# A change to a kernel

A Trainium2 kernel in raw Bass. Each change is traced through the code before it is run; then its result is given, and at the end why.

## The inputs

The reference program's inputs, by name, type and shape:

~~~text
x: float32 [32, 32, 128]
cond_1024: float32 [32, 128]
L0_cond_Wx: float32 [128, 128]
L0_cond_Wh: float32 [128, 128]
L0_cond_b: float32 [128]
L0_ffn_norm_scale: float32 [128]
L0_ffn_wg: float32 [128, 16]
L0_ffn_bg: float32 [16]
L0_ffn_w1: float32 [16, 128, 256]
L0_ffn_b1: float32 [16, 256]
L0_ffn_w2: float32 [16, 128, 128]
L0_ffn_b2: float32 [16, 128]
~~~

## The kernel

This version passes the check below.

~~~python
import concourse.bass as bass
from concourse import mybir
from contextlib import ExitStack
def adaln_rnn_moe_kernel(nc, wx_x, small, bg, w1, w2, b2, out):
    F32 = mybir.dt.float32
    F32R = mybir.dt.float32r
    U32 = mybir.dt.uint32
    ALU = mybir.AluOpType
    ACT = mybir.ActivationFunctionType
    AX = mybir.AxisListType
    H, E, _, I = w1.shape
    D = wx_x.shape[0]
    NTOK = wx_x.shape[1] - H
    N, T = 32, NTOK // 32
    P = 128
    W = 512
    K = 4
    LIMIT, EPS = 7.0, 1e-05
    TL = P // N
    NT = NTOK // P
    NG = 4
    EG = E // NG
    NP = E // 2
    CHUNKS = [2, 2, 4]
    NC = len(CHUNKS)
    TILE0 = [sum(CHUNKS[:c]) for c in range(NC + 1)]
    EXPERTS = [W // (n * P) for n in CHUNKS]
    UNIT0 = [sum(E // r for r in EXPERTS[:c]) for c in range(NC + 1)]
    NU = UNIT0[NC]
    GAP = 1
    WARM, WARM_START, WARM_MORE = 512, 6, 3
    LAG = 6
    POOL_LAG = 3
    ACT_DEPTH, SUM_DEPTH = 8, 6
    GROUP0 = list(range(CHUNKS[0])) + list(range(CHUNKS[0], NT + 1, 2))
    W1_SHARED = 3
    XW_AT = [0, 3, 0, 1, 2, 1, 2, 3]
    XW_GAP = {1: 5, 2: 6, 3: 7, 4: 3, 6: 4}
    NQ = NT // 2
    PW = 2 * P
    FIRST = UNIT0[NC - 1]
    SPLIT = [u for u in range(FIRST + 2, NU - 4) if u % 4]
    SPLIT_RUNS = [[u for u in SPLIT if u // 4 == k] for k in sorted({u // 4 for u in SPLIT})]
    W2_HIGH, W2_LOW = [13, 14, 17], [16, 17, 18]
    SPLIT_DEPTH = 3
    DVE_PRODUCT = list(range(FIRST + 4, NU, 2))
    STEP_SLOTS = 2
    W1_AT = TL + 1
    HEAD = TL * CHUNKS[0]
    STATS = [None] + [(TL * 2 * (q + 1) - 1 - HEAD) // STEP_SLOTS + 1 for q in range(1, NQ)]
    RSTD = [None] + [v + 1 for v in STATS[1:]]
    GATES = [0] + [v + 2 for v in STATS[1:]]
    GATES_T = [v + 1 for v in GATES[:-1]] + [None]
    LAST_T = GATES[-1] + 2
    ADD_H = 3
    GATE_HALF = [2, 0, 1, 2]
    GATE_GROUPS = 4
    EQ = E // GATE_GROUPS
    GR = 5 * E
    LOW_AT = 32
    ctx = ExitStack()
    with ctx:
        def sb(name, shape, dt=F32):
            return ctx.enter_context(nc.sbuf_tensor(name, shape, dt))
        def pb(name):
            return ctx.enter_context(nc.psum_tensor(name, [P, W], F32))
        def sem(name):
            return ctx.enter_context(nc.semaphore(name))
        wx_x_sb = sb("wx_x_sb", [D, H + NT * P])
        wx_sb, xT = wx_x_sb[:, 0:H], wx_x_sb[:, H:H + NT * P]
        SM = small.shape[1]
        small_h = sb("small_h", [P, SM + T * N])
        wh_sb = small_h[:, 0:H]
        b_col = small_h[:, H:H + 2]
        b1_sb = small_h[:, H + 2:H + 2 + 2 * E]
        wg_sb = small_h[:, H + 2 + 2 * E:H + 2 + 3 * E]
        hT = small_h[:, SM - N:SM + T * N]
        bg_sb = sb("bg_sb", [P, E])
        b2_sb = sb("b2_sb", [GR, H])
        b2_w = sb("b2_w", [GR, H], F32R)
        w1_sb = sb("w1_sb", [H, E, 2, I])
        w2_sb = sb("w2_sb", [P, E, H])
        warm = nc.const_aps.tensor(1.0, [P, WARM], mybir.dt.bfloat16)
        ident = sb("ident", [P, P])
        zeros = sb("zeros", [P, P])
        ones = sb("ones", [P, 1])
        neg_half = sb("neg_half", [P, 1])
        euler = sb("euler", [P, 2, K - 1])
        limit_col = sb("limit_col", [P, 1])
        iota_e = sb("iota_e", [P, E])
        wg_scaled = sb("wg_scaled", [H, E])
        lim_b1a = sb("lim_b1a", [P, E])
        one_b1b = sb("one_b1b", [P, E])
        w1_hi = sb("w1_hi", [H, E, 2, P], F32R)
        w1_lo = sb("w1_lo", [H, E, 2, P], F32R)
        sq = sb("sq", [H, NT * P])
        xn = sb("xn", [H, NT * P])
        xn_hi = sb("xn_hi", [H, NT * P], F32R)
        xn_lo = sb("xn_lo", [H, NT * P], F32R)
        meansq = sb("meansq", [P, NT])
        rstd = sb("rstd", [P, NT])
        raw = sb("raw", [P, NT, E])
        logits = sb("logits", [P, NT, E])
        top = sb("top", [P, NT, 8])
        top_i = sb("top_i", [P, NT, 8], U32)
        top_f = sb("top_f", [P, NT, K])
        diff = sb("diff", [P, NT, K])
        expo = sb("expo", [P, NT, K])
        den = sb("den", [P, NT])
        inv = sb("inv", [P, NT])
        hot = sb("hot", [P, NT, E, K])
        gate_sum = sb("gate_sum", [P, NT, E])
        gates_w = sb("gates_w", [P, NT, 6 * E])
        gT = sb("gT", [E, NT * P])
        gS = sb("gS", [GR, NT * P], F32R)
        gate_rows = nc.dram_tensor("gate_rows", [NQ, E, PW], F32)
        gate_cols = sb("gate_cols", [P, 3, E, PW])
        lin = sb("lin", [P, 2, W])
        act = sb("act", [P, ACT_DEPTH, W])
        actg = sb("actg", [P, SUM_DEPTH, W])
        act_hi = sb("act_hi", [P, SPLIT_DEPTH, W], F32R)
        act_lo = sb("act_lo", [P, SPLIT_DEPTH, W], F32R)
        w2_hi = sb("w2_hi", [P, len(SPLIT), H], F32R)
        w2_lo = sb("w2_lo", [P, len(SPLIT), H], F32R)
        yT = sb("yT", [P, NT * P])
        psA = [pb("psA0"), pb("psA1")]
        psB = [pb("psB0"), pb("psB1")]
        psX, psY, psR, psM = pb("psX"), pb("psY"), pb("psR"), pb("psM")
        wx_x0_loaded = sem("wx_x0_loaded")
        small_loaded = sem("small_loaded")
        x1_loaded = sem("x1_loaded")
        x_loaded = sem("x_loaded")
        bg_loaded = sem("bg_loaded")
        b2_loaded = sem("b2_loaded")
        w1_loaded = [sem(f"w1_loaded{g}") for g in range(NG)]
        w2_loaded = [sem(f"w2_loaded{g}") for g in range(NG)]
        ident_ready = sem("ident_ready")
        consts_ready = sem("consts_ready")
        b1_ready = sem("b1_ready")
        wg_ready = sem("wg_ready")
        w1_ready = sem("w1_ready")
        w1_half_ready = sem("w1_half_ready")
        w1_hi_ready = sem("w1_hi_ready")
        m_mm = sem("m_mm")
        sum1_mm = sem("sum1_mm")
        raw_mm = sem("raw_mm")
        raw_read = sem("raw_read")
        m_read = sem("m_read")
        step_mm = sem("step_mm")
        step_done = sem("step_done")
        sq_ready = sem("sq_ready")
        mean_ready = sem("mean_ready")
        xh_ready = sem("xh_ready")
        rstd_ready = sem("rstd_ready")
        xn_hi_ready = sem("xn_hi_ready")
        xn_ready = sem("xn_ready")
        top_ready = sem("top_ready")
        index_ready = sem("index_ready")
        hot_ready = sem("hot_ready")
        inv_ready = sem("inv_ready")
        scale_done = sem("scale_done")
        rows_written = sem("rows_written")
        cols_loaded = [[sem(f"cols_loaded{q}_{k}") for k in range(GATE_GROUPS)] for q in range(NQ)]
        gates_mm = sem("gates_mm")
        gT_ready = sem("gT_ready")
        gS_high = sem("gS_high")
        gS_ready = sem("gS_ready")
        b2_ready = sem("b2_ready")
        a_mm = sem("a_mm")
        b_mm = sem("b_mm")
        y_mm = sem("y_mm")
        y_done = sem("y_done")
        relu_done = sem("relu_done")
        swish_done = sem("swish_done")
        lin_done = sem("lin_done")
        act_done = sem("act_done")
        actg_done = sem("actg_done")
        actg_tail = sem("actg_tail")
        actg_dve = sem("actg_dve")
        act_hi_ready = sem("act_hi_ready")
        act_lo_ready = sem("act_lo_ready")
        w2_hi_ready = sem("w2_hi_ready")
        w2_lo_ready = sem("w2_lo_ready")
        yT_ready = sem("yT_ready")
        stored = sem("stored")
        dve_chain = sem("dve_chain")
        pool_chain = sem("pool_chain")
        block = ctx.enter_context(nc.Block())
        def cols(c):
            return slice(TILE0[c] * P, TILE0[c + 1] * P)
        def tiles(c):
            return slice(TILE0[c], TILE0[c + 1])
        def group_tiles(g):
            return range(GROUP0[g], GROUP0[g + 1])
        def group_cols(g, at=0):
            return slice(at + GROUP0[g] * P, at + GROUP0[g + 1] * P)
        def last_group(c):
            return GROUP0.index(TILE0[c + 1]) - 1
        def pair_tiles(q):
            return range(2 * q, 2 * q + 2)
        def pair_group(q):
            return GROUP0.index(2 * q + 2) - 1
        def first_pair(c):
            return TILE0[c] // 2
        def unit(u):
            c = max(k for k in range(NC) if UNIT0[k] <= u)
            return c, (u - UNIT0[c]) * EXPERTS[c], EXPERTS[c]
        def part(c, k):
            return slice(k * CHUNKS[c] * P, (k + 1) * CHUNKS[c] * P)
        def width(u):
            c, e0, r = unit(u)
            return r * CHUNKS[c] * P
        def pieces(u):
            h = W // 2
            return [slice(0, h), slice(h, W)] if u == NU - 1 else [slice(0, width(u))]
        def w2_run(i):
            run = SPLIT_RUNS[i]
            k = SPLIT.index(run[0])
            return slice(k, k + len(run)), slice(run[0] - FIRST, run[-1] + 1 - FIRST)
        def split_slot(u):
            return u + LAG - (1 if u < NU - LAG else 2)
        def wait_product(eng, u):
            if u in DVE_PRODUCT:
                eng.wait_ge(actg_dve, DVE_PRODUCT.index(u) + 1)
            else:
                eng.wait_ge(actg_done, u + 1 - len([b for b in DVE_PRODUCT if b < u]))
        def y_bank(c):
            return psY if c == 0 else psR
        def y_end(k):
            o = [slice(0, PW), slice(PW, W)][k]
            return o, (psM if k else psY)[:, 0:o.stop - o.start]
        def gate_block(u, o):
            c, e0, r = unit(u)
            k = GATE_HALF[first_pair(c)]
            if r > 1:
                return gate_cols[:, k, e0:e0 + r, :]
            return gate_cols[:, k + o.start // PW:k + o.stop // PW, e0, :]
        def by_pair(t):
            return t.rearrange("p (r n) -> p r n", n=PW)
        def gates_here(eng, u):
            c, e0, r = unit(u)
            for q in range(first_pair(c), first_pair(c + 1)):
                for k in range(e0 // EQ, (e0 + r - 1) // EQ + 1):
                    eng.wait_ge(cols_loaded[q][k], 16)
        def w1_low_count(p, a):
            return p + 1 if p < W1_SHARED else 2 * p - W1_SHARED + a + 1
        def steps_at(u, slot):
            t = HEAD + STEP_SLOTS * u + slot
            return [t] if slot < STEP_SLOTS and t < T else []
        def xw_cols(j, n):
            k = XW_AT[j]
            return (psX if j == 1 else psY if j in (0, 3, 4) else psR)[:, k * P:(k + n) * P]
        def step_psum(t):
            k = t % TL
            return xw_cols(t // TL, 1)[:, k * N:(k + 1) * N]
        def at(table, v):
            return [k for k, w in enumerate(table) if w is not None and w == v]
        def psM_turn(what):
            order = [("stats", 0), ("rstd", 0), ("rstd", 1)]
            later = []
            for q in range(1, NQ):
                g = pair_group(q)
                later += [(STATS[q], 1, ("stats", g)), (RSTD[q], 2, ("rstd", g))]
            order += [k[2] for k in sorted(later, key=lambda k: k[:2])]
            return order.index(what) + 1
        def store(eng, o, ps=slice(0, P)):
            eng.dma_start(out[ps, o], yT[ps, o]).then_inc(stored, 16)
        @block.sync
        def _(sp):
            sp.dma_start(wx_x_sb[:, 0:H + P], wx_x[:, 0:H + P]).then_inc(wx_x0_loaded, 16)
            sp.dma_start(wx_x_sb[:, H + P:H + 3 * P], wx_x[:, H + P:H + 3 * P]).then_inc(x1_loaded, 16)
            sp.dma_start(wx_x_sb[:, H + 3 * P:], wx_x[:, H + 3 * P:]).then_inc(x_loaded, 16)
            for g in range(NG):
                ge = slice(g * EG, (g + 1) * EG)
                sp.dma_start(w1_sb[:, ge, :, :], w1[:, ge, :, :]).then_inc(w1_loaded[g], 16)
                if g == 1:
                    sp.dma_start(bg_sb[:, :], bg.partition_broadcast(P)).then_inc(bg_loaded, 16)
            for g in range(NG):
                ge = slice(g * EG, (g + 1) * EG)
                sp.dma_start(w2_sb[:, ge, :], w2[:, ge, :]).then_inc(w2_loaded[g], 16)
            def spread_gates(q):
                qc = slice(q * PW, (q + 1) * PW)
                sp.wait_ge(gT_ready, q + 1)
                sp.dma_start(gate_rows[q, :, :], gT[:, qc]).then_inc(rows_written, 16)
                sp.wait_ge(rows_written, 16 * (q + 1))
                if GATE_HALF[q] in GATE_HALF[:q]:
                    sp.wait_ge(actg_done, UNIT0[1])
                for k in range(GATE_GROUPS):
                    es = slice(k * EQ, (k + 1) * EQ)
                    sp.dma_start(gate_cols[:, GATE_HALF[q], es, :],
                                 gate_rows[q, es, :].partition_broadcast(P)).then_inc(cols_loaded[q][k], 16)
            for q in range(NQ):
                spread_gates(q)
            for c in range(NC - 1):
                sp.wait_ge(yT_ready, c + 1)
                store(sp, cols(c))
            for k in range(2):
                o = slice((NT - 4 + 2 * k) * P, (NT - 2 + 2 * k) * P)
                sp.wait_ge(yT_ready, NC + k)
                store(sp, o, slice(0, P) if k == 0 else slice(0, P // 2))
            sp.wait_ge(stored, 16 * (NC + 2))
        @block.gpsimd
        def _(pool):
            chain = [0]
            def link(ins):
                chain[0] += 1
                ins.then_inc(pool_chain, 1)
                pool.wait_ge(pool_chain, chain[0])
            link(nc.gpsimd.memset(zeros[:, :], 0.0))
            nc.gpsimd.affine_select(out=ident[:, :], in_=zeros[:, :], compare_op=ALU.not_equal, fill=1.0, base=0,
                                    pattern=[[-1, P]], channel_multiplier=1).then_inc(ident_ready, 1)
            nc.gpsimd.memset(ones[:, :], 1.0)
            nc.gpsimd.memset(neg_half[:, :], -0.5)
            nc.gpsimd.memset(euler[:, :, :], 2.718281828459045)
            nc.gpsimd.memset(limit_col[:, :], LIMIT)
            nc.gpsimd.memset(expo[:, :, 0:1], 1.0)
            nc.gpsimd.memset(gates_w[:, :, :], 0.0)
            nc.gpsimd.iota(iota_e[:, :], pattern=[[1, E]], base=0, channel_multiplier=0,
                           allow_small_or_imprecise_dtypes=True).then_inc(consts_ready, 1)
            pool.wait_ge(consts_ready, 1)
            def power_rstd(g):
                ts = group_tiles(g)
                if g == 1:
                    pool.wait_ge(mean_ready, 1)
                else:
                    pool.wait_ge(m_read, psM_turn(("stats", g)))
                nc.gpsimd.tensor_tensor(rstd[:, ts.start:ts.stop], meansq[:, ts.start:ts.stop],
                                        neg_half[:, :].to_broadcast([P, len(ts)]), ALU.pow).then_inc(rstd_ready, 1)
            def power_expo(q):
                tq = slice(2 * q, 2 * q + 2)
                pool.wait_ge(top_ready, q + 1)
                chain[0] += 1
                nc.gpsimd.tensor_tensor(expo[:, tq, 1:K], euler[:, :, :], diff[:, tq, 1:K],
                                        ALU.pow).then_inc(pool_chain, 1)
            def place_expo(q):
                pool.wait_ge(pool_chain, chain[0])
                pool.wait_ge(index_ready, q + 1)
                tq = slice(2 * q, 2 * q + 2)
                nc.gpsimd.tensor_tensor(hot[:, tq, :, :], hot[:, tq, :, :],
                                        expo[:, tq, :].rearrange("p j (o k) -> p j o k", o=1)
                                        .to_broadcast([P, 2, E, K]), ALU.mult).then_inc(hot_ready, 1)
            def xn_low(g):
                pool.wait_ge(xn_hi_ready, g + 1)
                pool.wait_ge(m_read, psM_turn(("rstd", g)))
                nc.gpsimd.tensor_tensor(xn_lo[:, group_cols(g)], xn[:, group_cols(g)],
                                        xn_hi[:, group_cols(g)].bitcast(F32), ALU.subtract).then_inc(xn_ready, 1)
            def w1_low(p, a):
                pool.wait_ge(w1_hi_ready, 2 * p + a + 1)
                pe_ = slice(2 * p, 2 * p + 2)
                nc.gpsimd.tensor_tensor(w1_lo[:, pe_, a, :], w1_sb[:, pe_, a, :], w1_hi[:, pe_, a, :].bitcast(F32),
                                        ALU.subtract).then_inc(w1_half_ready, 1)
            def add_residuals(q):
                qc = slice(q * PW, (q + 1) * PW)
                pool.wait_ge(step_done, 2 * TL * (q + 1))
                pool.wait_ge(x_loaded if q else x1_loaded, 16)
                nc.gpsimd.tensor_tensor(xT[:, qc], xT[:, qc], hT[:, N + q * PW:N + (q + 1) * PW],
                                        ALU.add).then_inc(xh_ready, 1)
            def gate_product(u):
                pool.wait_ge(act_done, u + 1)
                gates_here(pool, u)
                if u >= SUM_DEPTH:
                    pool.wait_ge(y_mm, u - SUM_DEPTH + 1)
                w = slice(0, width(u))
                nc.gpsimd.tensor_tensor(by_pair(actg[:, u % SUM_DEPTH, w]), by_pair(act[:, u % ACT_DEPTH, w]),
                                        gate_block(u, w), ALU.mult).then_inc(actg_done, 1)
            def act_low(u):
                i = SPLIT.index(u)
                pool.wait_ge(act_hi_ready, i + 1)
                if i >= SPLIT_DEPTH:
                    pool.wait_ge(y_mm, SPLIT[i - SPLIT_DEPTH] + 1)
                nc.gpsimd.tensor_tensor(act_lo[:, i % SPLIT_DEPTH, :], actg[:, u % SUM_DEPTH, :],
                                        act_hi[:, i % SPLIT_DEPTH, :].bitcast(F32), ALU.subtract).then_inc(act_lo_ready, 1)
            def w2_low(i):
                to, es = w2_run(i)
                pool.wait_ge(w2_hi_ready, i + 1)
                nc.gpsimd.tensor_tensor(w2_lo[:, to, :], w2_sb[:, es, :], w2_hi[:, to, :].bitcast(F32),
                                        ALU.subtract).then_inc(w2_lo_ready, 1)
            power_rstd(0)
            power_rstd(1)
            for p in range(W1_SHARED):
                w1_low(p, 1)
            power_expo(0)
            place_expo(0)
            for p in range(W1_SHARED, NP):
                for a in range(2):
                    w1_low(p, a)
            for v in range(NU - 1 + POOL_LAG):
                for q in at(RSTD, v - 1):
                    xn_low(pair_group(q))
                for q in at(STATS, v):
                    power_rstd(pair_group(q))
                for q in at(RSTD, v):
                    power_expo(q)
                    place_expo(q)
                for i in at(W2_LOW, v):
                    w2_low(i)
                if v >= POOL_LAG and v - POOL_LAG not in DVE_PRODUCT:
                    gate_product(v - POOL_LAG)
                for u in SPLIT:
                    if split_slot(u) == v:
                        act_low(u)
                for q in at(GATES, v - 1):
                    add_residuals(q)
        @block.scalar
        def _(acte):
            acte.dma_start(small_h[:, 0:SM], small).then_inc(small_loaded, 16)
            acte.dma_start(b2_sb[:, :], b2).then_inc(b2_loaded, 16)
            acte.wait_ge(ident_ready, 1)
            nc.scalar.activation(act[:, 0, 0:1], zeros[:, 0:1], ACT.Gelu_apprx_sigmoid)
            def tanh(t):
                acte.wait_ge(step_mm, t + 1)
                nc.scalar.activation(hT[:, (t + 1) * N:(t + 2) * N], step_psum(t), ACT.Tanh,
                                     bias=b_col[:, 0:1]).then_inc(step_done, 1)
            def w1_high(k):
                p, a = k // 2, k % 2
                pe_ = slice(2 * p, 2 * p + 2)
                acte.wait_ge(w1_loaded[2 * p // EG], 16)
                nc.scalar.activation(w1_hi[:, pe_, a, :], w1_sb[:, pe_, a, :], ACT.Copy).then_inc(w1_hi_ready, 1)
            def square(g):
                acte.wait_ge(step_done, TL * GROUP0[g + 1])
                nc.scalar.activation(sq[:, group_cols(g)], hT[:, group_cols(g, N)], ACT.Square).then_inc(sq_ready, 1)
            def scale_gates(q):
                acte.wait_ge(inv_ready, q + 1)
                for j in pair_tiles(q):
                    last = nc.scalar.activation(
                        gates_w[:, j, :].rearrange("p (a b e) -> p a b e", a=3, b=2)[:, :, 0, :],
                        gate_sum[:, j, :].rearrange("p (a e) -> p a e", a=1).to_broadcast([P, 3, E]),
                        ACT.Copy, scale=inv[:, j:j + 1])
                last.then_inc(scale_done, 1)
            def copy_gates(q):
                acte.wait_ge(gates_mm, q + 1)
                qc = slice(q * PW, (q + 1) * PW)
                nc.scalar.activation(gT[:, qc], psX[0:E, 0:PW], ACT.Copy).then_inc(gT_ready, 1)
                nc.scalar.activation(gS[:, qc], psX[0:GR, 0:PW], ACT.Copy).then_inc(gS_high, 1)
            def act_high(u):
                i = SPLIT.index(u)
                wait_product(acte, u)
                if i >= SPLIT_DEPTH:
                    acte.wait_ge(y_mm, SPLIT[i - SPLIT_DEPTH] + 1)
                nc.scalar.activation(act_hi[:, i % SPLIT_DEPTH, :], actg[:, u % SUM_DEPTH, :],
                                     ACT.Copy).then_inc(act_hi_ready, 1)
            def w2_high(i):
                to, es = w2_run(i)
                for g in range(NG):
                    acte.wait_ge(w2_loaded[g], 16)
                nc.scalar.activation(w2_hi[:, to, :], w2_sb[:, es, :], ACT.Copy).then_inc(w2_hi_ready, 1)
            acte.wait_ge(small_loaded, 16)
            for t in range(HEAD):
                tanh(t)
                if t == TL:
                    square(0)
                elif t == HEAD - 1:
                    square(1)
                elif t >= W1_AT:
                    w1_high(t - W1_AT)
            acte.wait_ge(consts_ready, 1)
            for k in range(HEAD - 1 - W1_AT, 2 * NP):
                w1_high(k)
            for u in range(NU):
                c, e0, r = unit(u)
                for k in SPLIT:
                    if split_slot(k) == u:
                        act_high(k)
                if u == 0:
                    acte.wait_ge(b1_ready, 1)
                acte.wait_ge(a_mm, u + 1)
                for k in range(r):
                    if k == 1 and u < LAG:
                        for t in steps_at(u, 0):
                            tanh(t)
                    o = part(c, k)
                    last = nc.scalar.activation(psA[u % 2][:, o], psA[u % 2][:, o], ACT.Relu, scale=-1.0,
                                                bias=lim_b1a[:, e0 + k:e0 + k + 1])
                last.then_inc(relu_done, 1)
                if u >= LAG:
                    for t in steps_at(u, 0):
                        tanh(t)
                for q in range(1, NQ):
                    if GATES[q] + 1 == u:
                        scale_gates(q)
                acte.wait_ge(relu_done, u + 1)
                w = width(u)
                nc.scalar.activation(psA[u % 2][:, 0:w], psA[u % 2][:, 0:w], ACT.Gelu_apprx_sigmoid, scale=-1.0,
                                     bias=limit_col[:, :]).then_inc(swish_done, 1)
                for t in steps_at(u, 1):
                    tanh(t)
                if u == GATES[0]:
                    scale_gates(0)
                for q in at(GATES_T, u):
                    copy_gates(q)
                if u == LAST_T:
                    copy_gates(NQ - 1)
                for q in at(STATS, u + 1):
                    square(pair_group(q))
                for i in at(W2_HIGH, u):
                    w2_high(i)
            acte.wait_ge(yT_ready, NC + 1)
            store(acte, slice((NT - 2) * P, NT * P), slice(P // 2, P))
        @block.vector
        def _(dve):
            chain = [0]
            def link(ins):
                chain[0] += 1
                ins.then_inc(dve_chain, 1)
                dve.wait_ge(dve_chain, chain[0])
            def stats(g):
                ts = group_tiles(g)
                n = len(ts)
                if g == 1:
                    dve.wait_ge(sum1_mm, 1)
                else:
                    dve.wait_ge(m_mm, psM_turn(("stats", g)))
                mean = nc.vector.tensor_scalar(meansq[:, ts.start:ts.stop], (psX if g == 1 else psM)[:, 0:n], 1.0 / H, EPS,
                                               ALU.mult, ALU.add)
                if g < CHUNKS[0]:
                    mean.then_inc(mean_ready if g else m_read, 1)
                else:
                    copy_raw(ts, psM).then_inc(m_read, 1)
            def copy_raw(ts, bank):
                return nc.vector.tensor_copy(raw[:, ts.start:ts.stop, :], bank[:, 16:16 + len(ts) * E]
                                             .rearrange("p (j e) -> p j e", e=E))
            def normalise(g):
                m = psM_turn(("rstd", g))
                dve.wait_ge(m_mm, m)
                h, n = hT[:, group_cols(g, N)], psM[:, 0:len(group_tiles(g)) * P]
                nc.vector.scalar_tensor_tensor(xn_hi[:, group_cols(g)], h, b_col[:, 1:2], n, ALU.mult,
                                               ALU.mult).then_inc(xn_hi_ready, 1)
                nc.vector.scalar_tensor_tensor(xn[:, group_cols(g)], h, b_col[:, 1:2], n, ALU.mult,
                                               ALU.mult).then_inc(m_read, 1)
                if g >= CHUNKS[0]:
                    return
                dve.wait_ge(m_read, m)
                dve.wait_ge(xn_hi_ready, g + 1)
                nc.vector.tensor_tensor(xn_lo[:, group_cols(g)], xn[:, group_cols(g)],
                                        xn_hi[:, group_cols(g)].bitcast(F32), ALU.subtract).then_inc(xn_ready, 1)
            def mark(ins):
                chain[0] += 1
                ins.then_inc(dve_chain, 1)
            def settled():
                dve.wait_ge(dve_chain, chain[0])
            def route_logits(q):
                dve.wait_ge(rstd_ready, pair_group(q) + 1)
                for j in pair_tiles(q):
                    last = nc.vector.scalar_tensor_tensor(logits[:, j, :], raw[:, j, :], rstd[:, j:j + 1], bg_sb[:, :],
                                                          ALU.mult, ALU.add)
                mark(last)
            def route_top(q):
                settled()
                for j in pair_tiles(q):
                    last = nc.vector.max(top[:, j, :], logits[:, j, :])
                mark(last)
            def route_index(q):
                settled()
                ts = slice(2 * q, 2 * q + 2)
                nc.vector.tensor_tensor(diff[:, ts, :], top[:, ts, 0:K], top[:, ts, 0:1].to_broadcast([P, 2, K]),
                                        ALU.subtract).then_inc(top_ready, 1)
                for j in pair_tiles(q):
                    last = nc.vector.max_index(top_i[:, j, :], top[:, j, :], logits[:, j, :])
                mark(last)
            def route_float(q):
                settled()
                mark(nc.vector.tensor_copy(top_f[:, 2 * q:2 * q + 2, :], top_i[:, 2 * q:2 * q + 2, 0:K]))
            def route_hot(q):
                settled()
                ts = slice(2 * q, 2 * q + 2)
                nc.vector.tensor_tensor(
                    hot[:, ts, :, :],
                    iota_e[:, :].rearrange("p (a e o) -> p a e o", a=1, o=1).to_broadcast([P, 2, E, K]),
                    top_f[:, ts, :].rearrange("p j (o k) -> p j o k", o=1).to_broadcast([P, 2, E, K]),
                    ALU.is_equal).then_inc(index_ready, 1)
            def gates_sum(q):
                dve.wait_ge(hot_ready, q + 1)
                ts = slice(2 * q, 2 * q + 2)
                nc.vector.tensor_reduce(gate_sum[:, ts, :], hot[:, ts, :, :], AX.X, ALU.add)
                mark(nc.vector.tensor_reduce(den[:, ts], expo[:, ts, :], AX.X, ALU.add))
            def gates_inverse(q):
                settled()
                nc.vector.reciprocal(inv[:, 2 * q:2 * q + 2], den[:, 2 * q:2 * q + 2]).then_inc(inv_ready, 1)
            def gates_low(q):
                dve.wait_ge(gS_high, q + 1)
                low, qc = slice(LOW_AT, LOW_AT + E), slice(q * PW, (q + 1) * PW)
                nc.vector.tensor_tensor(gS[low, qc], psX[low, 0:PW], gS[low, qc].bitcast(F32),
                                        ALU.subtract).then_inc(gS_ready, 1)
            def close_gates(q):
                gates_sum(q)
                gates_inverse(q)
            def b2_parts():
                dve.wait_ge(b2_loaded, 16)
                mark(nc.vector.tensor_copy(b2_w[:, :], b2_sb[:, :]))
                settled()
                low = slice(GR - E, GR)
                nc.vector.tensor_tensor(b2_w[low, :], b2_sb[low, :], b2_w[low, :].bitcast(F32),
                                        ALU.subtract).then_inc(b2_ready, 1)
            def w1_low(p):
                pe_ = slice(2 * p, 2 * p + 2)
                dve.wait_ge(w1_hi_ready, 2 * p + 1)
                nc.vector.tensor_tensor(w1_lo[:, pe_, 0, :], w1_sb[:, pe_, 0, :], w1_hi[:, pe_, 0, :].bitcast(F32),
                                        ALU.subtract).then_inc(w1_ready, 1)
            def add_h(c):
                dve.wait_ge(y_mm, UNIT0[c + 1])
                dve.wait_ge(xh_ready, first_pair(c + 1))
                nc.vector.tensor_tensor(yT[:, cols(c)], xT[:, cols(c)], y_bank(c)[:, 0:CHUNKS[c] * P],
                                        ALU.add).then_inc(yT_ready, 1)
            dve.wait_ge(small_loaded, 16)
            nc.vector.tensor_scalar(wg_scaled[:, :], wg_sb, b_col[:, 1:2], None, ALU.mult).then_inc(wg_ready, 1)
            nc.vector.tensor_scalar(lim_b1a[:, :], b1_sb[:, 0:E], -1.0, LIMIT, ALU.mult, ALU.add)
            nc.vector.tensor_scalar(one_b1b[:, :], b1_sb[:, E:2 * E], 1.0, None, ALU.add).then_inc(b1_ready, 1)
            b2_parts()
            stats(0)
            w1_low(0)
            normalise(0)
            stats(1)
            dve.wait_ge(raw_mm, 1)
            copy_raw(pair_tiles(0), psB[0]).then_inc(raw_read, 1)
            normalise(1)
            dve.wait_ge(consts_ready, 1)
            dve.wait_ge(bg_loaded, 16)
            route_logits(0)
            route_top(0)
            route_index(0)
            route_float(0)
            route_hot(0)
            w1_low(1)
            w1_low(2)
            close_gates(0)
            for v in range(NU):
                for c in range(NC - 1):
                    if v == UNIT0[c + 1] + LAG + (ADD_H if c == 0 else 0):
                        add_h(c)
                for q in at(RSTD, v - 1):
                    normalise(pair_group(q))
                if v < NU:
                    c, e0, r = unit(v)
                    dve.wait_ge(b_mm, v + 1)
                    for k in range(r):
                        o = part(c, k)
                        last = nc.vector.tensor_scalar(lin[:, v % 2, o], psB[v % 2][:, o],
                                                       one_b1b[:, e0 + k:e0 + k + 1], LIMIT + 1.0, ALU.add, ALU.min)
                    last.then_inc(lin_done, 1)
                for q in at(GATES_T, v - 1):
                    gates_low(q)
                if v == LAST_T + 1:
                    gates_low(NQ - 1)
                for q in at(STATS, v):
                    stats(pair_group(q))
                if v:
                    for q in at(GATES, v):
                        close_gates(q)
                if v < NU:
                    dve.wait_ge(lin_done, v + 1)
                    dve.wait_ge(swish_done, v + 1)
                    w = width(v)
                    if v in DVE_PRODUCT:
                        to = psX[:, 0:w]
                    else:
                        to = act[:, v % ACT_DEPTH, 0:w]
                        if v >= ACT_DEPTH and v - ACT_DEPTH not in DVE_PRODUCT:
                            wait_product(dve, v - ACT_DEPTH)
                    nc.vector.scalar_tensor_tensor(to, lin[:, v % 2, 0:w], 1.0 - LIMIT,
                                                   psA[v % 2][:, 0:w], ALU.max, ALU.mult).then_inc(act_done, 1)
                    if v in DVE_PRODUCT:
                        dve.wait_ge(act_done, v + 1)
                        gates_here(dve, v)
                        dve.wait_ge(y_mm, v - SUM_DEPTH + 1)
                        nc.vector.tensor_tensor(by_pair(actg[:, v % SUM_DEPTH, 0:w]), by_pair(psX[:, 0:w]),
                                                gate_block(v, slice(0, w)), ALU.mult).then_inc(actg_dve, 1)
                for q in at(RSTD, v):
                    route_logits(q)
                    route_top(q)
                    route_index(q)
                    route_float(q)
                    route_hot(q)
            u = NU - 1
            dve.wait_ge(act_done, NU)
            gates_here(dve, u)
            dve.wait_ge(y_mm, u - SUM_DEPTH + 1)
            for o in pieces(u):
                nc.vector.tensor_tensor(by_pair(actg[:, u % SUM_DEPTH, o]), by_pair(act[:, u % ACT_DEPTH, o]), gate_block(u, o),
                                        ALU.mult).then_inc(actg_tail, 1)
            dve.wait_ge(xh_ready, NQ)
            for k in range(2):
                dve.wait_ge(y_done, k + 1)
                o, y = y_end(k)
                o = slice((NT - 4) * P + o.start, (NT - 4) * P + o.stop)
                nc.vector.tensor_tensor(yT[:, o], xT[:, o], y, ALU.add).then_inc(yT_ready, 1)
        @block.tensor
        def _(pe):
            def turn(what):
                if psM_turn(what) > 1:
                    pe.wait_ge(m_read, psM_turn(what) - 1)
            def x_wx(j, n, start=True):
                pe.wait_ge(x_loaded if j > 2 else x1_loaded if j else wx_x0_loaded, 16)
                nc.tensor.matmul(xw_cols(j, n), wx_sb, xT[:, j * P:(j + n) * P], start=start, stop=True,
                                 skip_group_check=True)
            def step(t):
                if t:
                    pe.wait_ge(step_done, t)
                nc.tensor.matmul(step_psum(t), wh_sb, hT[:, t * N:(t + 1) * N], start=False, stop=True,
                                 skip_group_check=True).then_inc(step_mm, 1)
            def sums(g):
                pe.wait_ge(sq_ready, g + 1)
                if g != 1:
                    turn(("stats", g))
                bank = psX if g == 1 else psM
                for k, j in enumerate(group_tiles(g)):
                    last = nc.tensor.matmul(bank[:, k:k + 1], sq[:, j * P:(j + 1) * P], ones[:, :], start=True, stop=True)
                return last
            def raw_logits(ts, bank):
                for j in ts:
                    k = j % 2
                    last = nc.tensor.matmul(bank[:, 16 + k * E:16 + (k + 1) * E], hT[:, N + j * P:N + (j + 1) * P],
                                            wg_scaled[:, :], start=True, stop=True)
                return last
            def lay_rstd(g):
                pe.wait_ge(rstd_ready, g + 1)
                turn(("rstd", g))
                for k, j in enumerate(group_tiles(g)):
                    last = nc.tensor.transpose(psM[:, k * P:(k + 1) * P], rstd[:, j:j + 1].to_broadcast([P, P]),
                                               ident[:, :])
                last.then_inc(m_mm, 1)
            def keep_warm(n, w=WARM):
                for _ in range(n):
                    nc.tensor.matmul(psA[1][:, 0:w], warm[:, 0:P], warm[:, 0:w], start=True, stop=True)
            def transpose_gates(q):
                pe.wait_ge(scale_done, q + 1)
                if q:
                    pe.wait_ge(gS_ready, q)
                for k, j in enumerate(pair_tiles(q)):
                    last = nc.tensor.transpose(psX[0:GR, k * P:(k + 1) * P], gates_w[:, j, 0:GR], ident[:, :])
                last.then_inc(gates_mm, 1)
            def up(u, a, bank, done):
                c, e0, r = unit(u)
                passes = ((w1_hi, xn_hi), (w1_lo, xn_hi), (w1_hi, xn_lo))
                order = [(k, m) for k in range(r) for m in range(3)]
                first, end = [(k, 0) for k in range(r)], [(k, 2) for k in range(r)]
                if u == 0 and a == 0:
                    order = sorted(order, key=lambda km: km[1] == 2)
                    first, end = order[:1], order[-1:]
                for k, m in order:
                    if m == 2 and k == 0 and a == 0 and u == UNIT0[c]:
                        pe.wait_ge(xn_ready, last_group(c) + 1)
                    w, x_part = passes[m]
                    last = nc.tensor.matmul(bank[:, part(c, k)], w[:, e0 + k, a, :], x_part[:, cols(c)],
                                            start=((k, m) in first), stop=((k, m) in end))
                last.then_inc(done, 1)
            def y_parts(c):
                if c < NC - 1:
                    return [(slice(0, CHUNKS[c] * P), y_bank(c)[:, 0:CHUNKS[c] * P])]
                return [y_end(k) for k in range(2)]
            def down(u):
                c, e0, r = unit(u)
                n = CHUNKS[c] * P
                if u == UNIT0[c]:
                    if c == 0:
                        pe.wait_ge(b2_ready, 1)
                    elif c == 1:
                        pe.wait_ge(step_done, T)
                    else:
                        pe.wait_ge(yT_ready, 1)
                        pe.wait_ge(m_read, psM_turn(("rstd", pair_group(NQ - 1))))
                    pe.wait_ge(gS_ready, first_pair(c + 1))
                    for o, y in y_parts(c):
                        nc.tensor.matmul(y, b2_w[:, :], gS[:, cols(c)][:, o], start=True, stop=False)
                if u in SPLIT:
                    i = SPLIT.index(u)
                    pe.wait_ge(w2_lo_ready, [u in run for run in SPLIT_RUNS].index(True) + 1)
                    passes = ((w2_hi, act_hi), (w2_lo, act_hi), (w2_hi, act_lo))
                    for m, (w, x_part) in enumerate(passes):
                        if m == 2:
                            pe.wait_ge(act_lo_ready, i + 1)
                        else:
                            pe.wait_ge(act_hi_ready, i + 1)
                        for o, y in y_parts(c):
                            last = nc.tensor.matmul(y, w[:, i, :], x_part[:, i % SPLIT_DEPTH, o], start=False, stop=False)
                    last.then_inc(y_mm, 1)
                    return
                wait_product(pe, u)
                if c == 0:
                    pe.wait_ge(w2_loaded[(e0 + r - 1) // EG], 16)
                for k in range(r):
                    for o, y in y_parts(c):
                        a = part(c, k) if r > 1 else o
                        last = nc.tensor.matmul(y, w2_sb[:, e0 + k, :], actg[:, u % SUM_DEPTH, a],
                                                start=False, stop=(e0 + k == E - 1))
                last.then_inc(y_mm, 1)
            def down_half(u, k):
                c, e0, r = unit(u)
                o, y = y_end(k)
                if u < NU - 1:
                    wait_product(pe, u)
                else:
                    pe.wait_ge(actg_tail, 2)
                ins = nc.tensor.matmul(y, w2_sb[:, e0, :], actg[:, u % SUM_DEPTH, o],
                                       start=False, stop=(u == NU - 1))
                if u == NU - 1:
                    ins.then_inc(y_done, 1)
            keep_warm(WARM_START)
            x_wx(0, 1)
            keep_warm(1)
            x_wx(1, 1)
            x_wx(2, 1)
            keep_warm(WARM_MORE)
            pe.wait_ge(small_loaded, 16)
            for t in range(HEAD):
                step(t)
                if t in XW_GAP:
                    x_wx(XW_GAP[t], 1, start=False)
                elif t == TL + 1:
                    pe.wait_ge(consts_ready, 1)
                    sums(0).then_inc(m_mm, 1)
                elif t == HEAD - 1:
                    lay_rstd(0)
                keep_warm(GAP)
                if t in (0, HEAD - 1):
                    keep_warm(GAP)
            sums(1).then_inc(sum1_mm, 1)
            pe.wait_ge(wg_ready, 1)
            raw_logits(range(0, 2), psB[0]).then_inc(raw_mm, 1)
            keep_warm(2 * GAP)
            lay_rstd(1)
            keep_warm(2 * GAP)
            for v in range(NU):
                c, e0, r = unit(v)
                if c == 0:
                    pe.wait_ge(w1_ready if v < W1_SHARED else w1_half_ready, w1_low_count(v, 0))
                if v == UNIT0[c]:
                    pe.wait_ge(xn_hi_ready, last_group(c) + 1)
                if v >= 2:
                    pe.wait_ge(act_done, v - 1)
                up(v, 0, psA[v % 2], a_mm)
                if v < LAG:
                    for t in steps_at(v, 0):
                        step(t)
                if v >= 2:
                    pe.wait_ge(lin_done, v - 1)
                if v == 0:
                    pe.wait_ge(raw_read, 1)
                if c == 0:
                    pe.wait_ge(w1_half_ready, w1_low_count(v, 1))
                up(v, 1, psB[v % 2], b_mm)
                if v >= LAG:
                    for t in steps_at(v, 0):
                        step(t)
                if v < LAG:
                    for q in at(GATES_T, v):
                        transpose_gates(q)
                for q in at(STATS, v):
                    sums(pair_group(q))
                    raw_logits(pair_tiles(q), psM).then_inc(m_mm, 1)
                if v == LAST_T:
                    transpose_gates(NQ - 1)
                if v >= LAG:
                    down(v - LAG)
                    for q in at(GATES_T, v):
                        transpose_gates(q)
                for t in steps_at(v, 1):
                    step(t)
                for q in at(RSTD, v):
                    lay_rstd(pair_group(q))
            rest = range(SPLIT[-1] + 1, NU)
            for u in range(NU - LAG, rest.start):
                down(u)
            for u in rest:
                down_half(u, 0)
            for u in rest:
                down_half(u, 1)
def kernel(**inputs):
    import numpy as _np
    import concourse.bacc as _bacc
    from concourse import mybir as _mybir
    from concourse.bass_utils import run_bass_kernel_spmd as _run
    nc = _bacc.Bacc("TRN2", target_bir_lowering=False, num_devices=1)
    f = {k.split("_", 1)[1] if k.startswith("L0_") else k: _np.asarray(v) for k, v in inputs.items()}
    N, T, D = f["x"].shape
    w1 = f["ffn_w1"].reshape(f["ffn_w1"].shape[:2] + (-1, 2))
    b1 = f["ffn_b1"]
    laid = {
        "wx_x": _np.concatenate([f["cond_Wx"], f["x"].transpose(2, 1, 0).reshape(D, T * N)], axis=1),
        "small": _np.concatenate([f["cond_Wh"], f["cond_b"][:, None], f["ffn_norm_scale"][:, None], b1[:, 0::2].T,
                                  b1[:, 1::2].T, f["ffn_wg"], f["cond_1024"].T], axis=1),
        "bg": f["ffn_bg"],
        "w1": w1.transpose(1, 0, 3, 2),
        "w2": f["ffn_w2"].transpose(1, 0, 2),
        "b2": _np.tile(f["ffn_b2"], (5, 1)),
    }
    arrays, args = {}, []
    for name, a in laid.items():
        a = _np.ascontiguousarray(a)
        arrays[f"in_{name}"] = a
        args.append(nc.dram_tensor(f"in_{name}", a.shape, _mybir.dt.from_np(a.dtype), kind="ExternalInput").ap())
    out = nc.dram_tensor("out", (D, T * N), _mybir.dt.float32, kind="ExternalOutput").ap()
    adaln_rnn_moe_kernel(nc, *args, out)
    r = _run(nc, [arrays], core_ids=[0])
    return _np.ascontiguousarray(r.results[0]["out"].reshape(D, T, N).transpose(2, 1, 0))
~~~

## The check

Each version is built for the chip and then run in the instruction-level simulator with its race detector on. The run must end, and the outputs must be finite and agree with the reference within bounds. A version can fail by a data race, a semaphore race, a deadlock, NaN or inf, wrong values, a read of memory that it has not written, or a refusal by the build. The simulator fills memory that was never written with NaN and refuses most reads of bytes that still belong to an earlier tile.

## Change 1, to the kernel above

~~~diff
--- before.py
+++ after.py
@@ -33,13 +33,13 @@
     POOL_LAG = 3
     ACT_DEPTH, SUM_DEPTH = 8, 6
     GROUP0 = list(range(CHUNKS[0])) + list(range(CHUNKS[0], NT + 1, 2))
-    W1_SHARED = 3
+    W1_DVE = 2
     XW_AT = [0, 3, 0, 1, 2, 1, 2, 3]
-    XW_GAP = {1: 5, 2: 6, 3: 7, 4: 3, 6: 4}
+    XW_GAP = {2: 5, 3: 6, 4: 3, 6: 4, 7: 7}
     NQ = NT // 2
     PW = 2 * P
     FIRST = UNIT0[NC - 1]
-    SPLIT = [u for u in range(FIRST + 2, NU - 4) if u % 4]
+    SPLIT = list(range(FIRST, NU - 4))
     SPLIT_RUNS = [[u for u in SPLIT if u // 4 == k] for k in sorted({u // 4 for u in SPLIT})]
     W2_HIGH, W2_LOW = [13, 14, 17], [16, 17, 18]
     SPLIT_DEPTH = 3
@@ -49,6 +49,7 @@
     HEAD = TL * CHUNKS[0]
     STATS = [None] + [(TL * 2 * (q + 1) - 1 - HEAD) // STEP_SLOTS + 1 for q in range(1, NQ)]
     RSTD = [None] + [v + 1 for v in STATS[1:]]
+    POWER = [None, STATS[1] - 1] + STATS[2:]
     GATES = [0] + [v + 2 for v in STATS[1:]]
     GATES_T = [v + 1 for v in GATES[:-1]] + [None]
     LAST_T = GATES[-1] + 2
@@ -163,7 +164,6 @@
         cols_loaded = [[sem(f"cols_loaded{q}_{k}") for k in range(GATE_GROUPS)] for q in range(NQ)]
         gates_mm = sem("gates_mm")
         gT_ready = sem("gT_ready")
-        gS_high = sem("gS_high")
         gS_ready = sem("gS_ready")
         b2_ready = sem("b2_ready")
         a_mm = sem("a_mm")
@@ -243,7 +243,7 @@
                 for k in range(e0 // EQ, (e0 + r - 1) // EQ + 1):
                     eng.wait_ge(cols_loaded[q][k], 16)
         def w1_low_count(p, a):
-            return p + 1 if p < W1_SHARED else 2 * p - W1_SHARED + a + 1
+            return p + 1 if p < W1_DVE else 2 * (p - W1_DVE) + a + 1
         def steps_at(u, slot):
             t = HEAD + STEP_SLOTS * u + slot
             return [t] if slot < STEP_SLOTS and t < T else []
@@ -345,7 +345,7 @@
                 nc.gpsimd.tensor_tensor(xn_lo[:, group_cols(g)], xn[:, group_cols(g)],
                                         xn_hi[:, group_cols(g)].bitcast(F32), ALU.subtract).then_inc(xn_ready, 1)
             def w1_low(p, a):
-                pool.wait_ge(w1_hi_ready, 2 * p + a + 1)
+                pool.wait_ge(w1_hi_ready, 2 * (p - W1_DVE) + a + 1)
                 pe_ = slice(2 * p, 2 * p + 2)
                 nc.gpsimd.tensor_tensor(w1_lo[:, pe_, a, :], w1_sb[:, pe_, a, :], w1_hi[:, pe_, a, :].bitcast(F32),
                                         ALU.subtract).then_inc(w1_half_ready, 1)
@@ -377,17 +377,17 @@
                                         ALU.subtract).then_inc(w2_lo_ready, 1)
             power_rstd(0)
             power_rstd(1)
-            for p in range(W1_SHARED):
-                w1_low(p, 1)
+            for a in range(2):
+                w1_low(W1_DVE, a)
             power_expo(0)
             place_expo(0)
-            for p in range(W1_SHARED, NP):
+            for p in range(W1_DVE + 1, NP):
                 for a in range(2):
                     w1_low(p, a)
             for v in range(NU - 1 + POOL_LAG):
                 for q in at(RSTD, v - 1):
                     xn_low(pair_group(q))
-                for q in at(STATS, v):
+                for q in at(POWER, v):
                     power_rstd(pair_group(q))
                 for q in at(RSTD, v):
                     power_expo(q)
@@ -431,7 +431,6 @@
                 acte.wait_ge(gates_mm, q + 1)
                 qc = slice(q * PW, (q + 1) * PW)
                 nc.scalar.activation(gT[:, qc], psX[0:E, 0:PW], ACT.Copy).then_inc(gT_ready, 1)
-                nc.scalar.activation(gS[:, qc], psX[0:GR, 0:PW], ACT.Copy).then_inc(gS_high, 1)
             def act_high(u):
                 i = SPLIT.index(u)
                 wait_product(acte, u)
@@ -452,9 +451,9 @@
                 elif t == HEAD - 1:
                     square(1)
                 elif t >= W1_AT:
-                    w1_high(t - W1_AT)
+                    w1_high(2 * W1_DVE + t - W1_AT)
             acte.wait_ge(consts_ready, 1)
-            for k in range(HEAD - 1 - W1_AT, 2 * NP):
+            for k in range(2 * W1_DVE + HEAD - 1 - W1_AT, 2 * NP):
                 w1_high(k)
             for u in range(NU):
                 c, e0, r = unit(u)
@@ -576,9 +575,11 @@
             def gates_inverse(q):
                 settled()
                 nc.vector.reciprocal(inv[:, 2 * q:2 * q + 2], den[:, 2 * q:2 * q + 2]).then_inc(inv_ready, 1)
-            def gates_low(q):
-                dve.wait_ge(gS_high, q + 1)
+            def gates_halves(q):
+                dve.wait_ge(gT_ready, q + 1)
                 low, qc = slice(LOW_AT, LOW_AT + E), slice(q * PW, (q + 1) * PW)
+                mark(nc.vector.tensor_copy(gS[:, qc], psX[0:GR, 0:PW]))
+                settled()
                 nc.vector.tensor_tensor(gS[low, qc], psX[low, 0:PW], gS[low, qc].bitcast(F32),
                                         ALU.subtract).then_inc(gS_ready, 1)
             def close_gates(q):
@@ -591,10 +592,12 @@
                 low = slice(GR - E, GR)
                 nc.vector.tensor_tensor(b2_w[low, :], b2_sb[low, :], b2_w[low, :].bitcast(F32),
                                         ALU.subtract).then_inc(b2_ready, 1)
-            def w1_low(p):
+            def w1_halves(p):
+                dve.wait_ge(w1_loaded[2 * p // EG], 16)
                 pe_ = slice(2 * p, 2 * p + 2)
-                dve.wait_ge(w1_hi_ready, 2 * p + 1)
-                nc.vector.tensor_tensor(w1_lo[:, pe_, 0, :], w1_sb[:, pe_, 0, :], w1_hi[:, pe_, 0, :].bitcast(F32),
+                mark(nc.vector.tensor_copy(w1_hi[:, pe_, :, :], w1_sb[:, pe_, :, :]))
+                settled()
+                nc.vector.tensor_tensor(w1_lo[:, pe_, :, :], w1_sb[:, pe_, :, :], w1_hi[:, pe_, :, :].bitcast(F32),
                                         ALU.subtract).then_inc(w1_ready, 1)
             def add_h(c):
                 dve.wait_ge(y_mm, UNIT0[c + 1])
@@ -606,22 +609,22 @@
             nc.vector.tensor_scalar(lim_b1a[:, :], b1_sb[:, 0:E], -1.0, LIMIT, ALU.mult, ALU.add)
             nc.vector.tensor_scalar(one_b1b[:, :], b1_sb[:, E:2 * E], 1.0, None, ALU.add).then_inc(b1_ready, 1)
             b2_parts()
+            w1_halves(0)
             stats(0)
-            w1_low(0)
+            w1_halves(1)
             normalise(0)
             stats(1)
             dve.wait_ge(raw_mm, 1)
             copy_raw(pair_tiles(0), psB[0]).then_inc(raw_read, 1)
-            normalise(1)
             dve.wait_ge(consts_ready, 1)
             dve.wait_ge(bg_loaded, 16)
+            dve.wait_ge(raw_read, 1)
             route_logits(0)
+            normalise(1)
             route_top(0)
             route_index(0)
             route_float(0)
             route_hot(0)
-            w1_low(1)
-            w1_low(2)
             close_gates(0)
             for v in range(NU):
                 for c in range(NC - 1):
@@ -638,9 +641,9 @@
                                                        one_b1b[:, e0 + k:e0 + k + 1], LIMIT + 1.0, ALU.add, ALU.min)
                     last.then_inc(lin_done, 1)
                 for q in at(GATES_T, v - 1):
-                    gates_low(q)
+                    gates_halves(q)
                 if v == LAST_T + 1:
-                    gates_low(NQ - 1)
+                    gates_halves(NQ - 1)
                 for q in at(STATS, v):
                     stats(pair_group(q))
                 if v:
@@ -805,7 +808,7 @@
                 step(t)
                 if t in XW_GAP:
                     x_wx(XW_GAP[t], 1, start=False)
-                elif t == TL + 1:
+                if t == TL + 1:
                     pe.wait_ge(consts_ready, 1)
                     sums(0).then_inc(m_mm, 1)
                 elif t == HEAD - 1:
@@ -822,7 +825,7 @@
             for v in range(NU):
                 c, e0, r = unit(v)
                 if c == 0:
-                    pe.wait_ge(w1_ready if v < W1_SHARED else w1_half_ready, w1_low_count(v, 0))
+                    pe.wait_ge(w1_ready if v < W1_DVE else w1_half_ready, w1_low_count(v, 0))
                 if v == UNIT0[c]:
                     pe.wait_ge(xn_hi_ready, last_group(c) + 1)
                 if v >= 2:
@@ -835,7 +838,7 @@
                     pe.wait_ge(lin_done, v - 1)
                 if v == 0:
                     pe.wait_ge(raw_read, 1)
-                if c == 0:
+                if W1_DVE <= v < UNIT0[1]:
                     pe.wait_ge(w1_half_ready, w1_low_count(v, 1))
                 up(v, 1, psB[v % 2], b_mm)
                 if v >= LAG:
~~~

### Trace

1. Hunks in order.
 - Constants: `W1_DVE = 2` replaces `W1_SHARED`; `XW_GAP` moves tiles 5, 6, 7; `SPLIT` becomes contiguous (buffers w2_hi, w2_lo, act_hi, act_lo, actg).
 - `POWER` is new: Pool slots for `power_rstd` (meansq, rstd, rstd_ready).
 - `gS_high` is removed.
 - `w1_low_count` and Pool `w1_low` are re-based (w1_hi_ready, w1_half_ready); the Pool prologue and its loop table change.
 - ScalarE: `copy_gates` loses the gS copy; `w1_high` starts at k = 4.
 - VectorE: `gates_halves` and `w1_halves` replace `gates_low` and `w1_low`; `normalise(1)` moves behind `route_logits(0)`, and a raw_read wait appears.
 - TensorE: `elif` becomes `if`; the w1 waits change.

2. Sizes. The sums with hT and psR force H = D = P = 128, and I = 128; `LOW_AT = 32` equal to 2E gives E = 16; CHUNKS gives NT = 8, T = 32. Then UNIT0 = [0, 8, 16, 32], NU = 32, HEAD = 8, EG = 4, NP = 8, STATS = [-, 4, 8, 12], RSTD = [-, 5, 9, 13], GATES = [0, 6, 10, 14], GATES_T = [1, 7, 11, -], LAST_T = 16, POWER = [-, 3, 8, 12]. GROUP0 = [0, 1, 2, 4, 6, 8].

3. SPLIT was 18, 19, 21, 22, 23, 25, 26, 27; it is now 16..27, twelve units in three runs of four. W2_HIGH and W2_LOW have three entries each, so the counts still match. Run 0 takes w2_hi slots 0..3 from w2_sb experts 0..3; run 2 takes 8..11 from 8..11.

4. Does SBUF still fit? Bytes per partition: wx_x_sb 4608, small_h 1234*4 = 4936, bg 64, b2 and b2_w 1024, w1_sb 16384, w2_sb 8192, ident and zeros 1024, small constants 292 (wg_scaled included), w1_hi and w1_lo 32768, sq/xn/xn_hi/xn_lo 16384, meansq and rstd 64, raw and logits 1024, top..expo 896, den and inv 64, hot 2048, gate_sum 512, gates_w 3072, gT and gS 8192, gate_cols 49152, lin 4096, act 16384, actg 12288, act_hi and act_lo 12288, w2_hi and w2_lo 12288, yT 4096. The sum is 212140. The Trainium skill's SBUF page gives about 208 KiB usable on trn2, which is 212992. Some 850 bytes remain. Padding tiny tensors to 32 bytes costs about 116 bytes, to 64 about 400; `warm` comes from the constant pool, whose size is not printed. It fits on these figures, with a thin residual risk.

5. w1 counts. VectorE makes pairs 0 and 1, both halves, raising w1_ready to 1 and 2. TensorE at v = 0, 1 waits w1_ready 1, 2, and its second wait is skipped by `if W1_DVE <= v < UNIT0[1]`. Both halves are in that one subtract, so `up(v, 1, ...)` is covered. At v = 2 it waits w1_half_ready 1 then 2; at v = 7, 11 then 12. Pool issues (2,0), (2,1), then 3..7: twelve increments. ScalarE issues k = 4, 5 at t = 5, 6, then from 4+7-5 = 6 to 15: twelve increments, and Pool waits 2(p-2)+a+1, 1..12. All agree.

6. Is w1_hi read before VectorE's copy lands? `mark(...tensor_copy(w1_hi...))` then `settled()` precedes the subtract; the copy waits `w1_loaded[0]`. ScalarE writes only experts 4 upward, so the writers are disjoint. The 2x2x128 operand is contiguous, and f32r output from a VectorE copy is the form b2_w uses.

7. Prologue order on VectorE: stats(0) needs m_mm 1 from t = 5; normalise(0) needs lay_rstd(0), which needs Pool's rstd_ready 1, which needs m_read 1 from stats(0), already issued. stats(1) gives mean_ready, then Pool gives rstd_ready 2. `route_logits(0)` waits exactly rstd_ready 2, which does not need normalise(1). Its raw operand was written just before by VectorE; `dve.wait_ge(raw_read, 1)` orders that read. normalise(1) then waits m_mm 3; lay_rstd(1) needs m_read 2, from normalise(0). TensorE's up(0) needs xn_hi_ready 2, given afterwards. No cycle.

8. Pool prologue: w1_low(2, a) needs ScalarE's k = 4, 5, issued inside the tanh loop. power_expo(0) needs top_ready, which needs no w1_low. close_gates(0) waits hot_ready 1. Closed.

9. XW_GAP. Tiles 5, 6, 7 go to psR blocks 1, 2, 3 at t = 2, 3, 7; psR's bits were cleared by tile 2 with start=True, so start=False overwrites clear columns. No one reads psR until t = 8 at v = 0, later in TensorE's order. Tile 3 at t = 4 and tile 4 at t = 6 enter psY after step(4) waited step_done 4, so ScalarE's psY reads are over. At t = 7 `x_wx(7)` runs, and because `elif` became `if`, `lay_rstd(0)` still runs. Had it stayed `elif`, lay_rstd(0) would vanish; it does not.

10. POWER: Pool at v = 3 waits stats(2), issued by VectorE at v = 4, before gate_product(0). Does stats(2) need that product? VectorE at v = 4 needs b_mm 5, TensorE sums(2) at v = 4 needs sq_ready 3 from ScalarE at u = 3, with step 15 done at u = 3. The first consumer of a product is down(0) at v = 6; act has eight slots. No cycle. rstd_ready still rises in the order of groups 2, 3, 4.

11. Gates. With gS_high gone, who orders gS and psX? `dve.wait_ge(gT_ready, q + 1)` puts VectorE after ScalarE's psX read, so the PSUM page's bank collision cannot occur between them. The copy of all 80 rows is settled before the subtract on rows 32..47; gS_ready follows. The next transpose waits `gS_ready, q`, and gS_ready implies gT_ready, so both reads are finished. The fourth runs at VectorE v = 17, before psX is used at v = 20. All 80 rows come from the transpose. No remaining wait on gS_high.

12. New split units: is there a cycle? act_high(16) at ScalarE 21 waits actg_done 17, Pool v = 19, which needs act_done 17 and y_mm 11 (down(10), v = 16). act_low(16) is at Pool v = 21; down(16) at TensorE v = 22. VectorE v = 22 waits y_mm 17, down(16): that needs act_done 21, lin_done 21, yT_ready 1 (v = 17) and the low half, all earlier. Middle: act_high(20) at 25 waits actg_dve 1 and y_mm 18, down(17), v = 23, whose low half is at Pool v = 22. Last: act_high(26) at 30 waits y_mm 24 (down(23), v = 29); act_high(27) at 31 waits actg_done 28-4 = 24, Pool v = 30, and y_mm 25 (down(24), v = 30, low half at Pool v = 29). VectorE's tail waits y_mm 26, down(25), low half at Pool v = 30. All go backward in time.

13. Reuse of slots: actg[4] of unit 16 is rewritten by unit 22 after y_mm 17; down(16)'s third pass waits act_lo_ready 1, so ScalarE's and Pool's reads are finished. act_hi and act_lo slot i%3 is rewritten after y_mm of SPLIT[i-3], exactly its previous reader. `rest` is still 28..31, so the tail is unaltered.

14. Forecast. Counts, orders and lifetimes all close. The riskiest new access is VectorE's psX read for gS, closed by `dve.wait_ge(gT_ready, q + 1)` with the transpose's gS_ready wait; the remaining doubt is the 850-byte space margin. The version should pass.

Verdict before the run: it passes the check (chance of passing: 87 in 100).

### Result

The version passed the check. It also gave the right result on a Trainium2 chip.

## Why change 1 passed

A near version deadlocked:

~~~text
DeadlockException: Deadlock detected!
simulate(): machine quiescent with 23 timeline(s) still parked — deadlock:
  core 0 I-1110: parked on SemWait { wait: SyncWait { sync_type: semaphore, id: 131, ant_name: Some("rstd_ready"), wait_mode: sem_ge_imm, wait_value: Some(2), wait_reg: None }, receive_overhead_ns: 12 }
  core 0 I-120: parked on SemWait { wait: SyncWait { sync_type: semaphore, id: 129, ant_name: Some("mean_ready"), wait_mode: sem_ge_imm, wait_value: Some(1), wait_reg: None }, receive_overhead_ns: 35 }
[cut]
~~~

From that version to this one:

~~~diff
--- before.py
+++ after.py
@@ -809,5 +809,5 @@
                 if t in XW_GAP:
                     x_wx(XW_GAP[t], 1, start=False)
-                elif t == TL + 1:
+                if t == TL + 1:
                     pe.wait_ge(consts_ready, 1)
                     sums(0).then_inc(m_mm, 1)
~~~

The place most easily broken is TensorE's prologue. `XW_GAP` now holds `7: 7`, and t = 7 is also `HEAD - 1`, where `lay_rstd(0)` is issued. With HEAD = 8 and TL = 4, `if t == TL + 1:` starts a new chain, so at t = 7 both `x_wx(7, 1, start=False)` and `elif t == HEAD - 1:` run. The line does not alter t = 5, which is not a key of `XW_GAP`.

In the near version the single chain takes `x_wx` at t = 7 and never issues `lay_rstd(0)`. VectorE's `normalise(0)` then waits for m_mm 2, because `psM_turn(("rstd", 0))` is 2, and never reaches `stats(1)`. So `mean_ready` stays 0: the printed wait for 1 is Pool's `power_rstd(1)`. Pool cannot raise `rstd_ready` to 2. The printed wait for 2 is likely TensorE's `lay_rstd(1)`, since VectorE stops before `route_logits(0)`. VectorE's own wait is not among the two printed lines.

The old kernel kept `elif` safely because its `XW_GAP` had no key 7. The deciding rule comes from the code: one if/elif chain runs one branch per trip.

The trace in hindsight. The forecast was right. Step 9 decided it: "Had it stayed `elif`, lay_rstd(0) would vanish", which the near version's deadlock bears out; step 7 gives the waits that follow. The recount agrees: 212140 bytes is within about 208 KiB; there are twelve `w1_half_ready` increments; the `actg_done` target for unit 27 is 28-4 = 24. Step 4 rested on padding and a constant pool that are not printed; the result settles that the kernel fits. The separate chip run also gave the right result.

To carry over. When a key is added to a table tested at the head of an if/elif chain inside a loop, evaluate every later branch at that key and check that each instruction issued there still runs, with the semaphore increments it owes.
